# A change to a kernel

A Trainium2 kernel in Tile for eight cores. Each change is traced through the code before it is run; then its result is given, and at the end why.

## The inputs

From the reference program:

~~~python
kernel_name = 'mk_conv_preact_d2_conv_nchw512_13c884'
~~~

The reference program's inputs, by name, type and shape, before any split over the cores:

~~~text
x: bfloat16 [8, 512, 32, 32]
L0_conv_cv1_w: bfloat16 [512, 512, 1, 1]
L0_conv_cv1_bn: bfloat16 [4, 512]
L0_conv_cv2_w: bfloat16 [512, 1024, 1, 1]
L0_conv_cv2_bn: bfloat16 [4, 512]
L0_conv_m_cv1_w: bfloat16 [2, 256, 256, 3, 3]
L0_conv_m_cv1_bn: bfloat16 [2, 4, 256]
L0_conv_m_qkv_w: bfloat16 [2, 768, 256, 1, 1]
L0_conv_m_rw: bfloat16 [2, 1, 4, 64, 1, 32]
L0_conv_m_rh: bfloat16 [2, 1, 4, 64, 32, 1]
L0_conv_m_cv2_w: bfloat16 [2, 256, 256, 1, 1]
L0_conv_m_cv2_bn: bfloat16 [2, 4, 256]
L1_conv_conv_w: bfloat16 [512, 32, 3, 3]
L1_conv_bn1_gamma: bfloat16 [512]
L1_conv_bn1_beta: bfloat16 [512]
L1_conv_bn2_gamma: bfloat16 [512]
L1_conv_bn2_beta: bfloat16 [512]
L1_conv_prelu_a: bfloat16 [512]
~~~

## The kernel

This version passes the check below.

~~~python
from concourse import mybir
from concourse.libnrt import PhysicalAddress
from concourse.replica_groups import get_dma_mask_from_physical, logical_to_physical_core_id
import concourse.bass as bass
dt = mybir.dt
AF = mybir.ActivationFunctionType
ALU = mybir.AluOpType
AX = mybir.AxisListType
ET = mybir.EngineType
F32, F16, BF, I32 = dt.float32, dt.float16, dt.bfloat16, dt.int32
GROUPS = [list(range(8))]
def input_shard_spec():
    return {"x": (("core_a", "core_b", "hbm"), None, None, None)}
def kernel(tc, ins, outs):
    nc = tc.nc
    V, S, G, T, SY = nc.vector, nc.scalar, nc.gpsimd, nc.tensor, nc.sync
    out = outs[0]
    x_in = ins["x"]
    from contextlib import ExitStack
    with ExitStack() as es:
        pool = es.enter_context(tc.sbuf_pool(name="sb", bufs=1))
        work = es.enter_context(tc.sbuf_pool(name="wk", bufs=2))
        pph = ExitStack()
        pp = pph.enter_context(tc.psum_pool(name="ps", bufs=2))
        phase = ExitStack()
        ppool = phase.enter_context(tc.sbuf_pool(name="ph", bufs=1))
        def sb(shape, d, name):
            return pool.tile(shape, d, name=name)
        def pb(shape, d, name):
            return ppool.tile(shape, d, name=name)
        def mm(shape=(128, 512), d=F32, name="mm"):
            return pp.tile(list(shape), d, name=name, tag="mm")
        def big(name="big"):
            return pp.tile([128, 2, 512], F32, name=name, tag="S")
        manual = ExitStack()
        manual.enter_context(tc.manual_schedule(engines={ET.Pool}))
        xb = [sb([128, 1024], BF, f"xb{c}") for c in range(4)]
        xv = x_in[:, :, :, :].rearrange("o (c p) h w -> c p (o h w)", p=128)
        for c in range(4):
            (SY if c % 2 == 0 else S).dma_start(out=xb[c][:], in_=xv[c])
        cv1n = pb([128, 4, 512], BF, "cv1n")
        idb = sb([128, 128], BF, "idb")
        idh = sb([128, 128], F16, "idh")
        G.memset(idb[:], 0.0)
        G.affine_select(out=idb[:], in_=idb[:], pattern=[[-1, 128]], compare_op=ALU.not_equal, fill=1.0, base=0, channel_multiplier=1)
        g16 = sb([128, 128], F32, "g16")
        G.memset(g16[:], 1.0 / 16)
        G.affine_select(out=g16[:], in_=g16[:], pattern=[[-16, 8], [0, 16]], compare_op=ALU.is_ge, fill=0.0, base=0, channel_multiplier=1)
        G.affine_select(out=g16[:], in_=g16[:], pattern=[[16, 8], [0, 16]], compare_op=ALU.is_ge, fill=0.0, base=15, channel_multiplier=-1)
        ones = sb([128, 1], F32, "ones")
        G.memset(ones[:], 1.0)
        pw = sb([128, 16], F32, "pw")
        G.memset(pw[:], -0.5)
        ph5 = sb([128, 16], F32, "ph5")
        G.memset(ph5[:], 0.5)
        pm = sb([128, 2], F32, "pm")
        G.memset(pm[:, 0:1], -0.5)
        G.memset(pm[:, 1:2], -1.0)
        prm = sb([21, 512], BF, "prm")
        mcn = [pb([128, 2, 256 * 9], BF, f"mcn{i}") for i in range(2)]
        qkn = [pb([128, 6, 256], BF, f"qkn{i}") for i in range(2)]
        m2n = [pb([128, 2, 256], BF, f"m2n{i}") for i in range(2)]
        rwn = [pb([128, 2, 32], BF, f"rwn{i}") for i in range(2)]
        rhn = [pb([128, 2, 32], BF, f"rhn{i}") for i in range(2)]
        cv2n = pb([128, 4, 1024], BF, "cv2n")
        l1n = sb([128, 4, 288], BF, "l1n")
        SY.dma_start(out=cv1n[:], in_=ins["L0_conv_cv1_w"][:, :, :, :].rearrange("(b p) c h w -> p b (c h w)", p=128))
        G.dma_start(out=prm[0:4, :], in_=ins["L0_conv_cv1_bn"][:, :])
        G.dma_start(out=prm[4:8, :], in_=ins["L0_conv_cv2_bn"][:, :])
        G.dma_start(out=prm[8:16, 0:256], in_=ins["L0_conv_m_cv1_bn"][:, :, :].rearrange("i r c -> (i r) c"))
        G.dma_start(out=prm[8:16, 256:512], in_=ins["L0_conv_m_cv2_bn"][:, :, :].rearrange("i r c -> (i r) c"))
        for k, nm in enumerate(["bn1_gamma", "bn1_beta", "bn2_gamma", "bn2_beta", "prelu_a"]):
            G.dma_start(out=prm[16 + k:17 + k, :], in_=ins["L1_conv_" + nm][:].rearrange("(o c) -> o c", o=1))
        mv_ = ins["L0_conv_m_cv1_w"][:, :, :, :, :].rearrange("i (b p) c h w -> i b p (c h w)", p=128)
        for i in range(2):
            for b in range(2):
                (S if i == 0 and b == 1 else SY).dma_start(out=mcn[i][:, b, :], in_=mv_[i, b])
            SY.dma_start(out=qkn[i][:], in_=ins["L0_conv_m_qkv_w"][i].rearrange("(b p) c h w -> p b (c h w)", p=128))
            SY.dma_start(out=rwn[i][:], in_=ins["L0_conv_m_rw"][i].rearrange("o (b e) d h w -> (e d) b (o h w)", b=2))
            SY.dma_start(out=rhn[i][:], in_=ins["L0_conv_m_rh"][i].rearrange("o (b e) d h w -> (e d) b (o h w)", b=2))
            SY.dma_start(out=m2n[i][:], in_=ins["L0_conv_m_cv2_w"][i].rearrange("(b p) c h w -> p b (c h w)", p=128))
        SY.dma_start(out=cv2n[:], in_=ins["L0_conv_cv2_w"][:, :, :, :].rearrange("(b p) c h w -> p b (c h w)", p=128))
        SY.dma_start(out=l1n[:], in_=ins["L1_conv_conv_w"][:, :, :, :].rearrange("(b p) c h w -> p b (c h w)", p=128))
        V.tensor_copy(idh[:], idb[:])
        def rsqrt(dst, v, n):
            G.tensor_tensor(dst, v, pw[:, 0:n], ALU.pow)
        def chan_stats(dst, src_halves, name):
            st = work.tile([128, 2, 6], F32, name=name + "st", tag=name + "st")
            for k, s_ in enumerate(src_halves):
                V.bn_stats(st[:, k, :], s_)
            V.bn_aggr(dst, st[:].rearrange("p a b -> p (a b)"))
        cnt = [0]
        def evac(dst, src, eng=None):
            if eng == "act":
                S.copy(dst, src)
            else:
                V.tensor_copy(dst, src)
        def transposes(dst, srcs, ident=None, d=BF, eng=None):
            n = len(srcs)
            p = mm((128, 8, 128), d, name="tp")
            for k, s_ in enumerate(srcs):
                T.transpose(p[:, k, :], s_, (ident or idb)[:])
            evac(dst, p[:, 0:n, :].rearrange("p a b -> p (a b)"), eng)
        cv1T = pb([128, 4, 512], BF, "cv1T")
        def prep_cv1(half, eng):
            p = mm((128, 8, 128), BF, name="tp")
            for kb in range(4):
                for q in range(2):
                    T.transpose(p[:, kb * 2 + q, :], cv1n[:, half * 2 + q, kb * 128:(kb + 1) * 128], idb[:])
            evac(cv1T[:, :, half * 256:(half + 1) * 256], p[:].rearrange("p (a b) c -> p a (b c)", a=4), eng)
        def silu(dst, ps, blk, st, add=None, uact=False, x=False):
            sc, bi = SC[:, blk, st:st + 1], BI[:, blk, st:st + 1]
            shp = [128] + list(ps.shape[1:])
            t = work.tile(shp, F32, name="slt", tag="slt", bufs=2)
            u = work.tile(shp, F32, name="slu", tag="slu", bufs=2)
            S.activation(t[:], ps, AF.Tanh, scale=sc, bias=bi)
            if uact:
                S.activation(u[:], ps, AF.Identity, scale=sc, bias=bi)
            else:
                V.tensor_scalar(u[:], ps, sc, bi, ALU.mult, ALU.add)
            if add is None:
                V.scalar_tensor_tensor(dst, t[:], 1.0, u[:], ALU.add, ALU.mult)
            else:
                w = work.tile(shp, F16, name="slw", tag="slw", bufs=2)
                V.scalar_tensor_tensor(w[:], t[:], 1.0, u[:], ALU.add, ALU.mult)
                V.tensor_tensor(dst, w[:], add, ALU.add)
        mcT = [pb([128, 18, 256], BF, f"mcT{i}") for i in range(2)]
        qkT = [pb([128, 2, 768], BF, f"qkT{i}") for i in range(2)]
        m2T = [pb([128, 2, 256], BF, f"m2T{i}") for i in range(2)]
        rr = [pb([128, 2, 32, 32], F16, f"rr{i}") for i in range(2)]
        def conv_parts(i, engs):
            nat = mcn[i][:].rearrange("p b (c t) -> p b c t", t=9)
            fs = []
            for n, q0 in enumerate(range(0, 18, 4)):
                qs = range(q0, min(18, q0 + 4))
                def f(qs=qs, n=n):
                    transposes(mcT[i][:, qs[0]:qs[-1] + 1, :].rearrange("p a b -> p (a b)"),
                               [nat[:, mb, (q // 9) * 128:(q // 9 + 1) * 128, q % 9] for q in qs for mb in range(2)], eng=engs[n % len(engs)])
                fs.append((0.55, f))
            return fs
        def rest_parts(i, eng=None):
            def fq(kb):
                transposes(qkT[i][:, kb, :], [qkn[i][:, mb, kb * 128:(kb + 1) * 128] for mb in range(6)], eng=eng)
            def fm():
                transposes(m2T[i][:].rearrange("p a b -> p (a b)"), [m2n[i][:, mb, kb * 128:(kb + 1) * 128] for kb in range(2) for mb in range(2)], eng=eng)
            return [(0.4, lambda: fq(0)), (0.4, lambda: fq(1)), (0.3, fm)]
        def rr_sum(i, e=None):
            for b in range(2):
                (e or G).tensor_tensor(rr[i][:, b], rwn[i][:, b, :].rearrange("p (o w) -> p o w", o=1).to_broadcast([128, 32, 32]),
                                rhn[i][:, b, :].rearrange("p (h o) -> p h o", o=1).to_broadcast([128, 32, 32]), ALU.add)
        mv = sb([128, 4, 3], F32, "mv")
        rsum = sb([128, 2], F32, "rsum")
        junk = work.tile([128, 1024], BF, name="junk", tag="pt", bufs=3)
        S.activation(junk[:], xb[3][:], AF.Square, accum_out=rsum[:, 1:2])
        junk = work.tile([128, 1024], BF, name="junk", tag="pt", bufs=3)
        S.activation(junk[:], xb[3][:], AF.Copy, accum_out=rsum[:, 0:1])
        for c in range(3):
            chan_stats(mv[:, c, 0:2], [xb[c][:, 0:512], xb[c][:, 512:1024]], "gs")
        V.tensor_scalar(mv[:, 3, 0:2], rsum[:], 1.0 / 1024, None, ALU.mult)
        sqm = sb([128, 3, 1], F32, "sqm")
        V.tensor_tensor(sqm[:], mv[:, 0:3, 0:1], mv[:, 0:3, 0:1], ALU.mult)
        V.tensor_tensor(mv[:, 0:3, 1:2], mv[:, 0:3, 1:2], sqm[:], ALU.add)
        gp = mm((128, 4, 3), name="gp")
        T.matmul(gp[:, :, 0:2], lhsT=g16[:], rhs=mv[:, :, 0:2], start=True, stop=True)
        gm = sb([128, 4, 2], F32, "gm")
        V.tensor_copy(gm[:], gp[:, :, 0:2])
        gv = sb([128, 4], F32, "gv")
        V.tensor_tensor(gv[:], gm[:, :, 0], gm[:, :, 0], ALU.mult)
        V.tensor_tensor(gv[:], gm[:, :, 1], gv[:], ALU.subtract)
        V.tensor_scalar(gv[:], gv[:], 0.0, 1e-5, ALU.max, ALU.add)
        gr = sb([128, 4], F32, "gr")
        rsqrt(gr[:], gv[:], 4)
        gb = sb([128, 4], F32, "gb")
        V.scalar_tensor_tensor(gb[:], gm[:, :, 0], -1.0, gr[:], ALU.mult, ALU.mult)
        hx = pb([128, 4, 1024], F16, "hx")
        for hf in range(2):
            for c in range(4):
                sl = slice(hf * 512, (hf + 1) * 512)
                if c == 3:
                    S.activation(hx[:, c, sl], xb[c][:, sl], AF.Identity, scale=gr[:, c:c + 1], bias=gb[:, c:c + 1])
                else:
                    V.tensor_scalar(hx[:, c, sl], xb[c][:, sl], gr[:, c:c + 1], gb[:, c:c + 1], ALU.mult, ALU.add)
        prep_cv1(1, "act")
        ppt = mm((128, 4, 32), BF, name="ppt")
        for b in range(4):
            T.transpose(ppt[:, b, 0:21], prm[:, b * 128:(b + 1) * 128], idb[0:21, 0:21])
        PT = sb([128, 4, 21], F32, "PT")
        V.tensor_copy(PT[:], ppt[:, :, 0:21])
        bnv = PT[:, :, 0:16].rearrange("p b (s r) -> p b s r", r=4)
        vv = sb([128, 4, 4], F32, "vv")
        V.tensor_scalar(vv[:], bnv[:, :, :, 3], 1e-3, None, ALU.add)
        SC = sb([128, 4, 4], F32, "SC")
        G.tensor_tensor(SC[:, :, 0], vv[:, :, 0], pw[:, 0:4], ALU.pow)
        G.tensor_tensor(SC[:, :, 1:4], vv[:, :, 1:4], pw[:, 0:12].rearrange("p (a b) -> p a b", a=4), ALU.pow)
        BI = sb([128, 4, 4], F32, "BI")
        V.scalar_tensor_tensor(SC[:], SC[:], 0.5, bnv[:, :, :, 0], ALU.mult, ALU.mult)
        V.tensor_tensor(vv[:], bnv[:, :, :, 2], SC[:], ALU.mult)
        V.scalar_tensor_tensor(BI[:], bnv[:, :, :, 1], 0.5, vv[:], ALU.mult, ALU.subtract)
        c0 = conv_parts(0, ["act", None])
        r0 = rest_parts(0, "act")
        for _, f in c0:
            f()
        y0 = sb([128, 2, 2, 512], F16, "y0")
        yp = [sb([128, 2, 34, 34], F16, f"yp{k}") for k in range(2)]
        y3 = sb([128, 2, 2, 512], F16, "y3")
        for k in range(2):
            G.memset(yp[k][:, :, 0, :], 0.0)
            G.memset(yp[k][:, :, 33, :], 0.0)
            G.memset(yp[k][:, :, 1:33, 0:1], 0.0)
            G.memset(yp[k][:, :, 1:33, 33:34], 0.0)
        def win(t, b, r0, n, dy=1, dx=1):
            return t[:, b, r0 + dy:r0 + dy + n, dx:dx + 32]
        def rows(t, b, hf, dy=1, dx=1):
            return win(t, b, hf * 16, 16, dy, dx)
        def r32(ap):
            return ap.rearrange("p (r w) -> p r w", w=32)
        def cv1(mb, hf, ps):
            for kb in range(4):
                T.matmul(ps, lhsT=cv1T[:, kb, mb * 128:(mb + 1) * 128], rhs=hx[:, kb, hf * 512:(hf + 1) * 512], start=kb == 0, stop=kb == 3)
            if mb < 2:
                silu(y0[:, mb, hf, :], ps, mb, 0)
            else:
                silu(rows(yp[0], mb - 2, hf), r32(ps), mb, 0)
        for mb in (2, 3):
            ps = big("c1")
            for hf in range(2):
                cv1(mb, hf, ps[:, hf, :])
        z = pb([128, 2, 1024], F16, "z")
        qt = pb([128, 2, 1024], F16, "qt")
        kt = pb([128, 2, 1024], F16, "kt")
        vt = pb([128, 8, 4, 65], F16, "vt")
        G.memset(vt[:, :, :, 64:65], 1.0)
        on = pb([128, 8, 256], F16, "on")
        oT = pb([128, 2, 1024], F16, "oT")
        den = sb([128, 2, 32], F32, "den")
        def conv_group(i, mb, ps, r0, n):
            k = 0
            for kb in range(2):
                for tp in range(9):
                    T.matmul(ps, lhsT=mcT[i][:, kb * 9 + tp, mb * 128:(mb + 1) * 128],
                             rhs=win(yp[i], kb, r0, n, tp // 3, tp % 3), start=k == 0, stop=k == 17)
                    k += 1
            silu(z[:, mb, r0 * 32:(r0 + n) * 32], ps, mb, 2 + i)
        def q_half(i, b, hf):
            ps = mm(name="q")
            for kb in range(2):
                T.matmul(ps[:], lhsT=qkT[i][:, kb, b * 128:(b + 1) * 128], rhs=z[:, kb, hf * 512:(hf + 1) * 512], start=kb == 0, stop=kb == 1)
            S.copy(qt[:, b, hf * 512:(hf + 1) * 512], ps[:])
        def k_half(i, b, hf):
            ps = mm(name="k")
            for kb in range(2):
                T.matmul(ps[:], lhsT=qkT[i][:, kb, 256 + b * 128:256 + (b + 1) * 128], rhs=z[:, kb, hf * 512:(hf + 1) * 512], start=kb == 0, stop=kb == 1)
            V.tensor_tensor(kt[:, b, hf * 512:(hf + 1) * 512], ps[:], rr[i][:, b, hf * 16:(hf + 1) * 16, :].rearrange("p a b -> p (a b)"), ALU.add)
        def v_pair(i, jp):
            ps = mm((128, 2, 256), name="vps")
            for e in range(2):
                jb = jp * 2 + e
                for kb in range(2):
                    T.matmul(ps[:, e, :], lhsT=z[:, kb, jb * 128:(jb + 1) * 128], rhs=qkT[i][:, kb, 512:768], start=kb == 0, stop=kb == 1)
            V.tensor_copy(vt[:, jp * 2:jp * 2 + 2, :, 0:64], ps[:].rearrange("p e (h d) -> p e h d", h=4))
        def conv_top(i):
            for mb in range(2):
                ps = big("cva")
                conv_group(i, mb, ps[:, 0, 0:480], 0, 15)
        def conv_rest(i):
            ps = [big("cvb") for mb in range(2)]
            for mb in range(2):
                conv_group(i, mb, ps[mb][:, 0, 0:256], 15, 8)
            conv_group(i, 0, ps[0][:, 1, 0:288], 23, 9)
            for b in range(2):
                k_half(i, b, 0)
                q_half(i, b, 0)
            conv_group(i, 1, ps[1][:, 1, 0:288], 23, 9)
            v_pair(i, 0)
            v_pair(i, 1)
        fillers = []
        credit = [0.0]
        def fill(amount):
            credit[0] += amount
            while fillers and credit[0] >= 0:
                c_, f = fillers.pop(0)
                credit[0] -= c_
                f()
            if not fillers:
                credit[0] = min(credit[0], 0.0)
        def normalize(i, ih, b, o):
            for e in range(2):
                h = b * 2 + e
                oc = work.tile([128, 4, 65], F32, name="oc", tag="oc", bufs=2)
                V.tensor_copy(oc[:], o[e][:])
                dsl = den[:, i, ih * 16 + h * 4:ih * 16 + h * 4 + 4]
                G.tensor_copy(dsl, oc[:, :, 64])
                rc = work.tile([128, 4], F32, name="rc", tag="rc")
                V.reciprocal(rc[:], oc[:, :, 64])
                V.tensor_tensor(on[:, ih * 4:ih * 4 + 4, h * 64:(h + 1) * 64], oc[:, :, 0:64],
                                rc[:].rearrange("p (a o) -> p a o", o=1).to_broadcast([128, 4, 64]), ALU.mult)
        def back(i, ih, c):
            p = mm((128, 4, 128), F16, name="otp")
            for k in range(4):
                T.transpose(p[:, k, :], on[:, ih * 4 + k, c * 128:(c + 1) * 128], idh[:])
            V.tensor_copy(oT[:, c, ih * 512:(ih + 1) * 512], p[:].rearrange("p a b -> p (a b)"))
        def m2(i, ih, mb):
            ps = mm(name="m2")
            for kb in range(2):
                T.matmul(ps[:], lhsT=m2T[i][:, kb, mb * 128:(mb + 1) * 128], rhs=oT[:, kb, ih * 512:(ih + 1) * 512], start=kb == 0, stop=kb == 1)
            dst = rows(yp[1], mb, ih) if i == 0 else r32(y3[:, mb, ih, :])
            silu(dst, r32(ps[:]), 2 + mb, 2 + i, add=rows(yp[i], mb, ih))
        def attention(i, hooks):
            steps = [(ih, b, jb) for ih in range(2) for b in range(2) for jb in range(8)]
            pend = []
            o = {}
            for t in range(len(steps) + 1):
                if t < len(steps):
                    ih, b, jb = steps[t]
                    s_ = big("s")
                    for e in range(2):
                        T.matmul(s_[:, e, :], lhsT=kt[e * 64:(e + 1) * 64, b, jb * 128:(jb + 1) * 128],
                                 rhs=qt[e * 64:(e + 1) * 64, b, ih * 512:(ih + 1) * 512], start=True, stop=True)
                    p = work.tile([128, 2, 512], BF, name="pt", tag="pt", bufs=3)
                    S.activation(p[:], s_[:], AF.Exp, scale=0.125)
                    pend.append(p)
                for f in hooks.get(t, []):
                    f()
                if t:
                    ih, b, jb = steps[t - 1]
                    p = pend.pop(0)
                    if jb == 0:
                        o = [pp.tile([128, 4, 65], F32, name=f"o{e}", tag="o") for e in range(2)]
                    for e in range(2):
                        for ib in range(4):
                            T.matmul(o[e][:, ib, :], lhsT=p[:, e, ib * 128:(ib + 1) * 128], rhs=vt[:, jb, b * 2 + e, :],
                                     start=jb == 0 and ib == 0, stop=jb == 7 and ib == 3, skip_group_check=True)
                    if jb == 7:
                        normalize(i, ih, b, o)
                if t < len(steps):
                    fill(0.37)
        def exact(i, ih, b):
            for e in range(2):
                h = b * 2 + e
                for ib in range(ih * 4, ih * 4 + 4):
                    s_ = big("s")
                    for jh in range(2):
                        T.matmul(s_[:, jh, :], lhsT=qt[e * 64:(e + 1) * 64, b, ib * 128:(ib + 1) * 128],
                                 rhs=kt[e * 64:(e + 1) * 64, b, jh * 512:(jh + 1) * 512], start=True, stop=True)
                    mx = work.tile([128, 2], F32, name="mx", tag="mx")
                    V.tensor_reduce(mx[:, 0:1], s_[:].rearrange("p a b -> p (a b)"), axis=AX.X, op=ALU.max)
                    V.tensor_scalar(mx[:, 1:2], mx[:, 0:1], -0.125, None, ALU.mult)
                    p = work.tile([128, 8, 128], F16, name="pe", tag="pe", bufs=1)
                    sm = work.tile([128, 2], F32, name="sm", tag="sm")
                    S.activation(p[:].rearrange("p a b -> p (a b)"), s_[:].rearrange("p a b -> p (a b)"), AF.Exp, scale=0.125, bias=mx[:, 1:2], accum_out=sm[:, 0:1])
                    V.reciprocal(sm[:, 1:2], sm[:, 0:1])
                    tp = mm((128, 8, 128), F16, name="ptp")
                    for jb in range(8):
                        T.transpose(tp[:, jb, :], p[:, jb, :], idh[:])
                    pT = work.tile([128, 8, 128], F16, name="peT", tag="peT", bufs=1)
                    V.tensor_copy(pT[:], tp[:])
                    o = pp.tile([128, 65], F32, name="oe", tag="o")
                    for jb in range(8):
                        T.matmul(o[:], lhsT=pT[:, jb, :], rhs=vt[:, jb, h, :], start=jb == 0, stop=jb == 7)
                    V.tensor_scalar(on[:, ib, h * 64:(h + 1) * 64], o[:, 0:64], sm[:, 1:2], None, ALU.mult)
        def slow_block(i):
            conv_top(i)
            conv_rest(i)
            for b in range(2):
                k_half(i, b, 1)
                q_half(i, b, 1)
            v_pair(i, 2)
            v_pair(i, 3)
            for ih in range(2):
                for b in range(2):
                    exact(i, ih, b)
                for c in range(2):
                    back(i, ih, c)
                for mb in range(2):
                    m2(i, ih, mb)
        sw = sb([128, 4, 1], F32, "sw")
        eps2 = sb([128, 4, 1], F32, "eps2")
        wm = sb([128, 4, 2], F32, "wm")
        wab = sb([128, 4, 1], F32, "wab")
        bdT = [sb([128, 9, 128], BF, f"bdT{cb}") for cb in range(4)]
        bds = [pb([128, 9, 128], BF, f"bd{cb}") for cb in range(2)]
        def l1_stats(cb):
            st = work.tile([128, 6], F32, name="wst", tag="wst")
            V.bn_stats(st[:], l1n[:, cb, :])
            V.bn_aggr(wm[:, cb, :], st[:])
            wc = work.tile([128, 288], F32, name="wc", tag="wc", bufs=1)
            V.tensor_scalar(wc[:], l1n[:, cb, :], wm[:, cb, 0:1], None, ALU.subtract)
            V.tensor_reduce(wab[:, cb, :], wc[:], axis=AX.X, op=ALU.add, apply_absolute_value=True)
            bd = bds[cb % 2]
            if cb < 2:
                G.memset(bd[:], 0.0)
            w3 = l1n[:, cb, :].rearrange("p (c t) -> p t c", t=9)
            lt = work.tile([128, 9, 32], F32, name="lt", tag="lt", bufs=1)
            V.tensor_scalar(lt[:], w3, 0.0, None, ALU.is_lt)
            for g in range(4):
                gs = slice(g * 32, (g + 1) * 32)
                V.scalar_tensor_tensor(bd[gs, :, gs], w3[gs], 0.0, lt[gs], ALU.is_gt, ALU.subtract)
        def l1_t(cb, t0, t1):
            transposes(bdT[cb][:, t0:t1, :].rearrange("p a b -> p (a b)"), [bds[cb % 2][:, t, :] for t in range(t0, t1)])
        def l1_fin():
            V.tensor_scalar(wm[:, :, 1:2], wm[:, :, 1:2], 288.0 / 287.0, None, ALU.mult)
            V.tensor_tensor(sw[:], wab[:], wab[:], ALU.mult)
            V.reciprocal(sw[:], sw[:])
            V.scalar_tensor_tensor(eps2[:], sw[:], 1e-5 * 288.0 * 288.0, wm[:, :, 1:2], ALU.mult, ALU.mult)
        l1_parts = []
        for cb in range(4):
            l1_parts += [(0.0, lambda cb=cb: l1_stats(cb)), (0.35, lambda cb=cb: l1_t(cb, 0, 5)), (0.3, lambda cb=cb: l1_t(cb, 5, 9))]
        l1_parts.append((0.0, l1_fin))
        cv2s = cv2n[:].bitcast(F16)
        cv2T = sb([128, 8, 512], F16, "cv2T")
        BIh = sb([128, 4], F16, "BIh")
        def cv2_scale(mb):
            if mb == 0:
                V.tensor_copy(BIh[:], BI[:, :, 1])
            V.tensor_scalar(cv2s[:, mb, :], cv2n[:, mb, :], SC[:, mb, 1:2], None, ALU.mult)
        def cv2_t(kb):
            transposes(cv2T[:, kb:kb + 2, :].rearrange("p a b -> p (a b)"),
                       [cv2s[:, mb, (kb + q) * 128:(kb + q + 1) * 128] for q in range(2) for mb in range(4)], idh, F16)
        def yin(kb, hf):
            if kb < 2:
                return y0[:, kb, hf, :]
            if kb < 6:
                return rows(yp[kb // 2 - 1], kb % 2, hf)
            return y3[:, kb - 6, hf, :]
        c2p = sb([128, 1, 1024], F16, "c2p")
        def cv2_part(c, hf):
            ps = mm(name="c2p")
            for kb in range(6):
                T.matmul(ps[:], lhsT=cv2T[:, kb, c * 128:(c + 1) * 128], rhs=yin(kb, hf), start=kb == 0, stop=kb == 5)
            V.tensor_scalar(c2p[:, c, hf * 512:(hf + 1) * 512], ps[:], BI[:, c, 1:2], None, ALU.add)
        def cv1_y0(mb, hf):
            ps = mm(name="c1b")
            cv1(mb, hf, ps[:])
        sg = [sb([128, 34, 34], BF, f"sgn{c}") for c in range(4)]
        conv_top(0)
        for _, f in r0:
            f()
        rr_sum(0, V)
        conv_rest(0)
        fillers += [(0.0, lambda: prep_cv1(0, None))] + [(1.05, lambda mb=mb, hf=hf: cv1_y0(mb, hf)) for mb in range(2) for hf in range(2)]
        fillers += conv_parts(1, [None])
        fillers += rest_parts(1) + [(0, lambda: rr_sum(1))] + [(0.0, lambda mb=mb: cv2_scale(mb)) for mb in range(4)] + [(0.55, lambda kb=kb: cv2_t(kb)) for kb in range(0, 8, 2)] + l1_parts
        def hooks(i):
            return {
                0: [lambda: k_half(i, 0, 1)],
                1: [lambda: v_pair(i, 2)],
                2: [lambda: v_pair(i, 3)],
                4: [lambda: k_half(i, 1, 1)],
                10: [lambda: q_half(i, 0, 1)],
                12: [lambda: q_half(i, 1, 1)],
                18: [lambda: back(i, 0, 0)],
                19: [lambda: back(i, 0, 1)],
                21: [lambda: m2(i, 0, 0)],
                22: [lambda: m2(i, 0, 1)],
            }
        attention(0, hooks(0))
        for c in range(4):
            G.memset(sg[c][:, 0, :], 0.0)
            G.memset(sg[c][:, 33, :], 0.0)
            G.memset(sg[c][:, 1:33, 0:1], 0.0)
            G.memset(sg[c][:, 1:33, 33:34], 0.0)
        back(0, 1, 0)
        conv_ps = big("cva")
        conv_group(1, 0, conv_ps[:, 0, 0:480], 0, 15)
        back(0, 1, 1)
        m2(0, 1, 0)
        m2(0, 1, 1)
        conv_group(1, 1, conv_ps[:, 1, 0:480], 0, 15)
        conv_rest(1)
        fillers += [(1.6, lambda c=c, hf=hf: cv2_part(c, hf)) for c in range(1) for hf in range(2)]
        attention(1, hooks(1))
        for c in range(2):
            back(1, 1, c)
        for mb in range(2):
            m2(1, 1, mb)
        while fillers:
            fillers.pop(0)[1]()
        ok = sb([128, 2, 32], F32, "ok")
        ok2 = sb([128, 2, 32], F32, "ok2")
        oks = sb([128, 1], F32, "oks")
        V.tensor_scalar(ok[:], den[:], 1e-24, None, ALU.is_ge)
        V.tensor_scalar(ok2[:], den[:], 1e30, None, ALU.is_le)
        V.tensor_tensor(ok[:], ok[:], ok2[:], ALU.mult)
        V.tensor_reduce(oks[:], ok[:].rearrange("p a b -> p (a b)"), axis=AX.X, op=ALU.add)
        okp = mm((1, 1), name="okp")
        T.matmul(okp[:], lhsT=oks[:], rhs=ones[:], start=True, stop=True)
        fl = sb([1, 1], I32, "fl")
        V.tensor_scalar(fl[:], okp[:], -1.0, float(128 * 64), ALU.mult, ALU.add)
        manual.close()
        rv = nc.values_load(fl[0:1, 0:1], min_val=0, max_val=128 * 64)
        with tc.If(rv != 0):
            slow_block(0)
            slow_block(1)
            for hf in range(2):
                cv2_part(0, hf)
        phase.close()
        pph.close()
        tp_ = es.enter_context(tc.psum_pool(name="pt", bufs=3))
        def tbig(name):
            return tp_.tile([128, 2, 512], F32, name=name, tag="T")
        tpool = es.enter_context(tc.sbuf_pool(name="tl", bufs=1))
        def tb(shape, d, name):
            return tpool.tile(shape, d, name=name)
        x2 = [tb([128, 1024], F32, f"x2_{c}") for c in range(4)]
        h0 = [tb([128, 1024], F16, f"h0_{c}") for c in range(4)]
        xq = [tb([128, 1024], F16, f"xq_{c}") for c in range(4)]
        yo = [tb([128, 1024], BF, f"yo_{c}") for c in range(4)]
        s1 = [sb([128, 2], F32, f"s1_{c}") for c in range(4)]
        a1 = [sb([128, 8, 2], F32, f"a1_{c}") for c in range(4)]
        s2 = [sb([128, 2], F32, f"s2_{c}") for c in range(4)]
        a2 = [sb([128, 8, 2], F32, f"a2_{c}") for c in range(4)]
        rs = [tb([128, 8, 1024], BF, f"rs_{c}") for c in range(4)]
        KK = [sb([128, 32], F32, f"kk{c}") for c in range(4)]
        KB = [sb([128, 32], F32, f"kb{c}") for c in range(4)]
        psb = [None] * 4
        ov = out[:, :, :, :].rearrange("r (c p) h w -> c p r (h w)", p=128)
        eng = {ET.PE, ET.Activation, ET.DVE, ET.Pool}
        with tc.collective(replica_groups=GROUPS, shared_outs=[t[:] for t in a1 + a2 + rs], sems=12) as cc, tc.manual_schedule(engines=eng):
            st1 = [work.tile([128, 2, 6], F32, name="xst", tag="xst", bufs=4) for c in range(4)]
            st2 = [work.tile([128, 2, 6], F32, name="bst", tag="bst", bufs=4) for c in range(4)]
            psa = [None] * 4
            ta = {}
            def A_pe(c):
                ps = psa[c] = tbig("c2")
                for hf in range(2):
                    ks = (6, 7) if c == 0 else range(8)
                    T.matmul(ps[:, hf, :], lhsT=idh[:], rhs=c2p[:, 0, hf * 512:(hf + 1) * 512] if c == 0 else BIh[:, c:c + 1].to_broadcast([128, 512]), start=True, stop=False)
                    for kb in ks:
                        T.matmul(ps[:, hf, :], lhsT=cv2T[:, kb, c * 128:(c + 1) * 128], rhs=yin(kb, hf), start=False, stop=kb == 7)
            def A_act(c):
                for hf in range(2):
                    t = ta[c, hf] = tpool.tile([128, 512], F32, name="ta", tag="ta", bufs=4)
                    S.activation(t[:], psa[c][:, hf, :], AF.Tanh)
            def xs(c, hf):
                return x2[c][:, hf * 512:(hf + 1) * 512]
            def A_stt(c, hf):
                V.scalar_tensor_tensor(xs(c, hf), ta[c, hf][:], 1.0, psa[c][:, hf, :], ALU.add, ALU.mult)
            def A_add(c, hf, e):
                e.tensor_tensor(xs(c, hf), xs(c, hf), xb[c][:, hf * 512:(hf + 1) * 512], ALU.add)
            def A_bn(c, hf):
                V.bn_stats(st1[c][:, hf, :], xs(c, hf))
            def A_s1(c):
                k = KK[c]
                V.bn_aggr(k[:, 0:2], st1[c][:].rearrange("p a b -> p (a b)"))
                V.scalar_tensor_tensor(k[:, 20:21], k[:, 0:1], k[:, 0:1], k[:, 1:2], ALU.mult, ALU.add)
                V.tensor_scalar(k[:, 21:22], k[:, 0:1], -1.0, None, ALU.mult)
                V.tensor_copy(k[:, 22:23], k[:, 0:1])
                gp = tp_.tile([128, 3], F32, name="gp2", tag="g", bufs=2)
                T.matmul(gp[:], lhsT=g16[:], rhs=k[:, 20:23], start=True, stop=True)
                return gp
            def A_s2(c, gp):
                k = KK[c]
                V.tensor_copy(k[:, 4:7], gp[:])
                V.scalar_tensor_tensor(k[:, 7:8], k[:, 6:7], k[:, 5:6], k[:, 4:5], ALU.mult, ALU.add)
                V.tensor_scalar(k[:, 10:11], k[:, 7:8], 0.0, 1e-5, ALU.max, ALU.add)
                G.tensor_tensor(k[:, 12:13], k[:, 10:11], pw[:, 0:1], ALU.pow)
                V.tensor_tensor(k[:, 14:15], k[:, 0:1], k[:, 5:6], ALU.add)
                V.reciprocal(k[:, 13:14], k[:, 10:11])
                V.scalar_tensor_tensor(k[:, 15:16], k[:, 14:15], k[:, 14:15], k[:, 1:2], ALU.mult, ALU.add)
                V.tensor_tensor(s1[c][:, 1:2], k[:, 15:16], k[:, 13:14], ALU.mult)
            def A_s3(c):
                k = KK[c]
                V.tensor_tensor(s1[c][:, 0:1], k[:, 14:15], k[:, 12:13], ALU.mult)
                cc.remote_dma_broadcast_einops(a1[c][:], s1[c][:], remote_sem=cc.sems[c], repeat="R p f -> S p R f")
                V.tensor_tensor(k[:, 16:17], k[:, 5:6], k[:, 12:13], ALU.mult)
                V.tensor_tensor(k[:, 17:18], PT[:, c, 16:17], k[:, 12:13], ALU.mult)
                V.tensor_scalar(k[:, 19:20], k[:, 12:13], 1.0, None, ALU.add)
                V.tensor_tensor(k[:, 18:19], PT[:, c, 16:17], k[:, 16:17], ALU.mult)
            def B_h(c):
                k = KK[c]
                S.activation(h0[c][:], x2[c][:], AF.Identity, scale=k[:, 12:13], bias=k[:, 16:17])
            def B_q(c):
                k = KK[c]
                S.activation(xq[c][:], x2[c][:], AF.Identity, scale=k[:, 19:20], bias=k[:, 16:17])
            def B_s1(c):
                k, q = KK[c], KB[c]
                cc.wait_inc(cc.sems[c], 16, acquire=[a1[c][:]])
                V.tensor_reduce(q[:, 0:2], a1[c][:].rearrange("p r f -> p f r"), axis=AX.X, op=ALU.add)
                V.scalar_tensor_tensor(q[:, 2:3], q[:, 0:1], -1.0 / 64, q[:, 0:1], ALU.mult, ALU.mult)
                V.tensor_scalar(q[:, 3:4], q[:, 1:2], 0.125, 1e-5, ALU.mult, ALU.add)
                V.tensor_tensor(q[:, 4:5], q[:, 3:4], q[:, 2:3], ALU.add)
                V.tensor_scalar(q[:, 4:5], q[:, 4:5], 1e-5, None, ALU.max)
                G.tensor_tensor(q[:, 5:6], q[:, 4:5], ph5[:, 0:1], ALU.pow)
                V.scalar_tensor_tensor(q[:, 6:7], q[:, 0:1], -0.125, PT[:, c, 16:17], ALU.mult, ALU.mult)
                V.tensor_tensor(q[:, 6:7], q[:, 6:7], k[:, 18:19], ALU.add)
            def B_s2(c):
                k, q = KK[c], KB[c]
                V.scalar_tensor_tensor(q[:, 7:8], q[:, 5:6], PT[:, c, 17:18], q[:, 6:7], ALU.mult, ALU.add)
                S.activation(sg[c][:, 1:18, 1:33], r32(x2[c][:, 0:544]), AF.Sign, scale=k[:, 17:18], bias=q[:, 7:8])
                S.activation(sg[c][:, 18:33, 1:33], r32(x2[c][:, 544:1024]), AF.Sign, scale=k[:, 17:18], bias=q[:, 7:8])
            def B_pe(c):
                ps = psb[c] = tbig("bc")
                for hf in range(2):
                    for tp in range(9):
                        T.matmul(ps[:, hf, :], lhsT=bdT[c][:, tp, :], rhs=sg[c][:, hf * 16 + tp // 3:hf * 16 + tp // 3 + 16, tp % 3:tp % 3 + 32], start=tp == 0, stop=tp == 8)
            def B_bn(c, hf):
                V.bn_stats(st2[c][:, hf, :], psb[c][:, hf, :])
            def B_s3(c):
                q = KB[c]
                V.bn_aggr(q[:, 8:10], st2[c][:].rearrange("p a b -> p (a b)"))
                V.tensor_copy(s2[c][:, 0:1], q[:, 8:9])
                V.scalar_tensor_tensor(s2[c][:, 1:2], q[:, 8:9], q[:, 8:9], q[:, 9:10], ALU.mult, ALU.add)
                cc.remote_dma_broadcast_einops(a2[c][:], s2[c][:], remote_sem=cc.sems[4 + c], repeat="R p f -> S p R f")
                V.tensor_scalar(q[:, 17:18], PT[:, c, 20:21], -1.0, None, ALU.add)
            def C_s1(c):
                q = KB[c]
                cc.wait_inc(cc.sems[4 + c], 16, acquire=[a2[c][:]])
                V.tensor_reduce(q[:, 10:12], a2[c][:].rearrange("p r f -> p f r"), axis=AX.X, op=ALU.add)
                V.scalar_tensor_tensor(q[:, 12:13], q[:, 10:11], -1.0 / 64, q[:, 10:11], ALU.mult, ALU.mult)
                V.tensor_scalar(q[:, 16:17], q[:, 10:11], -0.125, None, ALU.mult)
                V.scalar_tensor_tensor(q[:, 13:14], q[:, 11:12], 0.125, q[:, 12:13], ALU.mult, ALU.add)
                V.tensor_scalar(q[:, 14:15], q[:, 13:14], 0.0, eps2[:, c, :], ALU.max, ALU.add)
                G.tensor_tensor(q[:, 15:16], q[:, 14:15], pw[:, 0:1], ALU.pow)
            def C_s2(c):
                q = KB[c]
                V.tensor_tensor(q[:, 18:19], q[:, 15:16], PT[:, c, 18:19], ALU.mult)
                V.scalar_tensor_tensor(q[:, 19:20], q[:, 18:19], q[:, 16:17], PT[:, c, 19:20], ALU.mult, ALU.add)
            ea = {}
            def C_act(c):
                q = KB[c]
                for hf in range(2):
                    e_ = ea[c, hf] = tpool.tile([128, 512], F16, name="e_", tag="e_", bufs=4)
                    S.activation(e_[:], psb[c][:, hf, :], AF.Identity, scale=q[:, 18:19], bias=q[:, 19:20])
            def C_el(c, hf):
                q = KB[c]
                sl = slice(hf * 512, (hf + 1) * 512)
                e_ = ea[c, hf]
                hh = tpool.tile([128, 512], F16, name="hh", tag="hh", bufs=2)
                g_ = tpool.tile([128, 512], F16, name="g_", tag="g_", bufs=2)
                V.tensor_tensor(hh[:], e_[:], h0[c][:, sl], ALU.add)
                V.tensor_tensor(g_[:], e_[:], xq[c][:, sl], ALU.add)
                V.tensor_scalar(hh[:], hh[:], 0.0, q[:, 17:18], ALU.min, ALU.mult)
                V.tensor_tensor(yo[c][:, sl], g_[:], hh[:], ALU.add)
            def C_send(c):
                for arm in tc.SwitchCoreId([ET.Pool], n=128):
                    rank = arm.logical % 8
                    ph = logical_to_physical_core_id(arm.logical - rank, 0, trn_type="TRN2")
                    pa = PhysicalAddress.from_phys(ph)
                    mask = get_dma_mask_from_physical(arm.pa.phys, ph)
                    cc.remote_dma(rs[c][:, rank, :], yo[c][:], remote_sem=cc.sems[8 + c], pid=pa.pnc, routing_id=pa.rid, dma_engine_mask=mask)
            A_pe(0)
            A_act(0)
            A_pe(1)
            A_act(1)
            A_stt(0, 0)
            A_add(0, 0, G)
            A_stt(0, 1)
            A_add(0, 1, V)
            A_bn(0, 1)
            A_bn(0, 0)
            gp = A_s1(0)
            A_pe(2)
            A_stt(1, 0)
            A_add(1, 0, G)
            A_s2(0, gp)
            A_stt(1, 1)
            A_s3(0)
            A_add(1, 1, V)
            B_h(0)
            B_s1(0)
            A_bn(1, 1)
            B_s2(0)
            A_act(2)
            B_pe(0)
            A_bn(1, 0)
            gp = A_s1(1)
            A_stt(2, 0)
            A_add(2, 0, G)
            A_s2(1, gp)
            A_stt(2, 1)
            A_s3(1)
            A_add(2, 1, G)
            B_q(0)
            A_bn(2, 0)
            B_s1(1)
            A_bn(2, 1)
            B_s2(1)
            A_pe(3)
            B_bn(0, 0)
            A_act(3)
            B_bn(0, 1)
            B_s3(0)
            B_pe(1)
            gp = A_s1(2)
            A_stt(3, 0)
            A_add(3, 0, G)
            C_s1(0)
            A_stt(3, 1)
            C_s2(0)
            C_act(0)
            A_s2(2, gp)
            C_el(0, 0)
            A_s3(2)
            C_el(0, 1)
            C_send(0)
            A_add(3, 1, G)
            B_h(1)
            B_q(1)
            B_s1(2)
            A_bn(3, 0)
            B_s2(2)
            B_bn(1, 0)
            B_bn(1, 1)
            B_s3(1)
            B_pe(2)
            A_bn(3, 1)
            gp = A_s1(3)
            C_s1(1)
            A_s2(3, gp)
            C_s2(1)
            C_act(1)
            A_s3(3)
            C_el(1, 0)
            C_el(1, 1)
            C_send(1)
            B_h(2)
            B_q(2)
            B_s1(3)
            B_s2(3)
            B_pe(3)
            B_bn(2, 0)
            B_bn(2, 1)
            B_s3(2)
            B_h(3)
            B_q(3)
            C_s1(2)
            C_s2(2)
            C_act(2)
            C_el(2, 0)
            C_el(2, 1)
            C_send(2)
            B_bn(3, 0)
            B_bn(3, 1)
            B_s3(3)
            C_s1(3)
            C_s2(3)
            C_act(3)
            C_el(3, 0)
            C_el(3, 1)
            C_send(3)
            for arm in tc.SwitchCoreId([ET.Pool, ET.SP], n=128):
                if arm.logical % 8 == 0:
                    ph = arm.pa.phys
                    n = 0
                    for r in range(8):
                        src = logical_to_physical_core_id(arm.logical + r, 0, trn_type="TRN2")
                        n += bin(get_dma_mask_from_physical(src, ph)).count("1")
                    for c in range(4):
                        cc.wait_inc(cc.sems[8 + c], n, acquire=[rs[c][:]])
                        SY.dma_start(out=ov[c], in_=rs[c][:])
~~~

## The check

Each version is built for the chip and then run in the instruction-level simulator with its race detector on. The run must end, and the outputs must be finite and agree with the reference within bounds. A version can fail by a data race, a semaphore race, a deadlock, NaN or inf, wrong values, a read of memory that it has not written, or a refusal by the build. The simulator fills memory that was never written with NaN and refuses most reads of bytes that still belong to an earlier tile. Tile gives a tile its slot at its first write; tiles of one tag take their slots in the order in which the code first writes them, while other ready work may be reordered; a deadlock over slots is found when the kernel is built.

## Change 1, to the kernel above

~~~diff
--- before.py
+++ after.py
@@ -33,7 +33,7 @@
         def big(name="big"):
             return pp.tile([128, 2, 512], F32, name=name, tag="S")
         manual = ExitStack()
-        manual.enter_context(tc.manual_schedule(engines={ET.Pool}))
+        manual.enter_context(tc.manual_schedule(engines={ET.PE, ET.Activation, ET.DVE, ET.Pool}))
         xb = [sb([128, 1024], BF, f"xb{c}") for c in range(4)]
         xv = x_in[:, :, :, :].rearrange("o (c p) h w -> c p (o h w)", p=128)
         for c in range(4):
@@ -148,6 +148,13 @@
             for b in range(2):
                 (e or G).tensor_tensor(rr[i][:, b], rwn[i][:, b, :].rearrange("p (o w) -> p o w", o=1).to_broadcast([128, 32, 32]),
                                 rhn[i][:, b, :].rearrange("p (h o) -> p h o", o=1).to_broadcast([128, 32, 32]), ALU.add)
+        y0 = sb([128, 2, 2, 512], F16, "y0")
+        yp = [sb([128, 2, 34, 34], F16, f"yp{k}") for k in range(2)]
+        for k in range(1):
+            G.memset(yp[k][:, :, 0, :], 0.0)
+            G.memset(yp[k][:, :, 33, :], 0.0)
+            G.memset(yp[k][:, :, 1:33, 0:1], 0.0)
+            G.memset(yp[k][:, :, 1:33, 33:34], 0.0)
         mv = sb([128, 4, 3], F32, "mv")
         rsum = sb([128, 2], F32, "rsum")
         junk = work.tile([128, 1024], BF, name="junk", tag="pt", bufs=3)
@@ -190,24 +197,19 @@
         vv = sb([128, 4, 4], F32, "vv")
         V.tensor_scalar(vv[:], bnv[:, :, :, 3], 1e-3, None, ALU.add)
         SC = sb([128, 4, 4], F32, "SC")
-        G.tensor_tensor(SC[:, :, 0], vv[:, :, 0], pw[:, 0:4], ALU.pow)
-        G.tensor_tensor(SC[:, :, 1:4], vv[:, :, 1:4], pw[:, 0:12].rearrange("p (a b) -> p a b", a=4), ALU.pow)
         BI = sb([128, 4, 4], F32, "BI")
-        V.scalar_tensor_tensor(SC[:], SC[:], 0.5, bnv[:, :, :, 0], ALU.mult, ALU.mult)
-        V.tensor_tensor(vv[:], bnv[:, :, :, 2], SC[:], ALU.mult)
-        V.scalar_tensor_tensor(BI[:], bnv[:, :, :, 1], 0.5, vv[:], ALU.mult, ALU.subtract)
+        def bn_pow(sl, n):
+            G.tensor_tensor(SC[:, :, sl], vv[:, :, sl], pw[:, 0:4 * n].rearrange("p (a b) -> p a b", a=4), ALU.pow)
+        def bn_cols(sl):
+            V.scalar_tensor_tensor(SC[:, :, sl], SC[:, :, sl], 0.5, bnv[:, :, sl, 0], ALU.mult, ALU.mult)
+            V.tensor_tensor(vv[:, :, sl], bnv[:, :, sl, 2], SC[:, :, sl], ALU.mult)
+            V.scalar_tensor_tensor(BI[:, :, sl], bnv[:, :, sl, 1], 0.5, vv[:, :, sl], ALU.mult, ALU.subtract)
+        bn_pow(slice(0, 1), 1)
+        bn_pow(slice(1, 4), 3)
+        bn_cols(slice(0, 1))
         c0 = conv_parts(0, ["act", None])
         r0 = rest_parts(0, "act")
-        for _, f in c0:
-            f()
-        y0 = sb([128, 2, 2, 512], F16, "y0")
-        yp = [sb([128, 2, 34, 34], F16, f"yp{k}") for k in range(2)]
         y3 = sb([128, 2, 2, 512], F16, "y3")
-        for k in range(2):
-            G.memset(yp[k][:, :, 0, :], 0.0)
-            G.memset(yp[k][:, :, 33, :], 0.0)
-            G.memset(yp[k][:, :, 1:33, 0:1], 0.0)
-            G.memset(yp[k][:, :, 1:33, 33:34], 0.0)
         def win(t, b, r0, n, dy=1, dx=1):
             return t[:, b, r0 + dy:r0 + dy + n, dx:dx + 32]
         def rows(t, b, hf, dy=1, dx=1):
@@ -221,15 +223,26 @@
                 silu(y0[:, mb, hf, :], ps, mb, 0)
             else:
                 silu(rows(yp[0], mb - 2, hf), r32(ps), mb, 0)
-        for mb in (2, 3):
-            ps = big("c1")
-            for hf in range(2):
-                cv1(mb, hf, ps[:, hf, :])
+        pc1 = [big("c1") for mb in range(2)]
+        cv1(2, 0, pc1[0][:, 0, :])
+        cv1(3, 0, pc1[1][:, 0, :])
+        bn_cols(slice(1, 4))
+        c0[0][1]()
+        cv1(2, 1, pc1[0][:, 1, :])
+        c0[1][1]()
+        cv1(3, 1, pc1[1][:, 1, :])
+        for _, f in c0[2:]:
+            f()
         z = pb([128, 2, 1024], F16, "z")
         qt = pb([128, 2, 1024], F16, "qt")
         kt = pb([128, 2, 1024], F16, "kt")
         vt = pb([128, 8, 4, 65], F16, "vt")
         G.memset(vt[:, :, :, 64:65], 1.0)
+        for k in range(1, 2):
+            G.memset(yp[k][:, :, 0, :], 0.0)
+            G.memset(yp[k][:, :, 33, :], 0.0)
+            G.memset(yp[k][:, :, 1:33, 0:1], 0.0)
+            G.memset(yp[k][:, :, 1:33, 33:34], 0.0)
         on = pb([128, 8, 256], F16, "on")
         oT = pb([128, 2, 1024], F16, "oT")
         den = sb([128, 2, 32], F32, "den")
@@ -319,7 +332,8 @@
                     p = work.tile([128, 2, 512], BF, name="pt", tag="pt", bufs=3)
                     S.activation(p[:], s_[:], AF.Exp, scale=0.125)
                     pend.append(p)
-                for f in hooks.get(t, []):
+                for c_, f in hooks.get(t, []):
+                    credit[0] -= c_
                     f()
                 if t:
                     ih, b, jb = steps[t - 1]
@@ -433,27 +447,32 @@
             cv1(mb, hf, ps[:])
         sg = [sb([128, 34, 34], BF, f"sgn{c}") for c in range(4)]
         conv_top(0)
+        rr_sum(0, V)
         for _, f in r0:
             f()
-        rr_sum(0, V)
         conv_rest(0)
-        fillers += [(0.0, lambda: prep_cv1(0, None))] + [(1.05, lambda mb=mb, hf=hf: cv1_y0(mb, hf)) for mb in range(2) for hf in range(2)]
-        fillers += conv_parts(1, [None])
-        fillers += rest_parts(1) + [(0, lambda: rr_sum(1))] + [(0.0, lambda mb=mb: cv2_scale(mb)) for mb in range(4)] + [(0.55, lambda kb=kb: cv2_t(kb)) for kb in range(0, 8, 2)] + l1_parts
+        fillers += conv_parts(1, [None]) + rest_parts(1) + [(0, lambda: rr_sum(1))]
+        need = len(fillers)
+        fillers += [(0.55, lambda: prep_cv1(0, None))] + [(1.05, lambda mb=mb, hf=hf: cv1_y0(mb, hf)) for mb in range(2) for hf in range(2)]
+        fillers += [(0.0, lambda mb=mb: cv2_scale(mb)) for mb in range(4)] + [(0.55, lambda kb=kb: cv2_t(kb)) for kb in range(0, 8, 2)] + l1_parts
+        total = len(fillers)
         def hooks(i):
             return {
-                0: [lambda: k_half(i, 0, 1)],
-                1: [lambda: v_pair(i, 2)],
-                2: [lambda: v_pair(i, 3)],
-                4: [lambda: k_half(i, 1, 1)],
-                10: [lambda: q_half(i, 0, 1)],
-                12: [lambda: q_half(i, 1, 1)],
-                18: [lambda: back(i, 0, 0)],
-                19: [lambda: back(i, 0, 1)],
-                21: [lambda: m2(i, 0, 0)],
-                22: [lambda: m2(i, 0, 1)],
+                0: [(0.53, lambda: k_half(i, 0, 1))],
+                1: [(1.05, lambda: v_pair(i, 2))],
+                2: [(1.05, lambda: v_pair(i, 3))],
+                4: [(0.53, lambda: k_half(i, 1, 1))],
+                10: [(0.53, lambda: q_half(i, 0, 1))],
+                12: [(0.53, lambda: q_half(i, 1, 1))],
+                18: [(0.26, lambda: back(i, 0, 0))],
+                19: [(0.26, lambda: back(i, 0, 1))],
+                21: [(0.53, lambda: m2(i, 0, 0))],
+                22: [(0.53, lambda: m2(i, 0, 1))],
             }
         attention(0, hooks(0))
+        while total - len(fillers) < need:
+            fillers.pop(0)[1]()
+        credit[0] = 0.0
         for c in range(4):
             G.memset(sg[c][:, 0, :], 0.0)
             G.memset(sg[c][:, 33, :], 0.0)
~~~

### Trace

1. The diff, in order:
 - `manual_schedule` grows from Pool to PE, Activation, DVE and Pool for the whole first phase.
 - `y0`, `yp` and the four border memsets of `yp[0]` move ahead of the group statistics.
 - The two `ALU.pow` calls become `bn_pow`. The three Vector lines become `bn_cols(sl)`, called for column 0, and later for columns 1:4.
 - The `cv1` loop becomes two live `big("c1")` tiles (tag "S") with `c0` parts (tag "mm") between them.
 - The `yp[1]` border memsets move after the `vt` memset.
 - Hooks become (cost, f) pairs that lower `credit[0]`.
 - `rr_sum(0, V)` runs before `r0`.
 - Fillers are reordered, with `need`, `total`, a flush loop and a credit reset after `attention(0)`.

2. Manual order on four engines. Can an engine stand before an instruction that needs a later one on that engine? Data dependencies point backwards in the text, so only slots can close a cycle: a tile whose first write precedes the last access of the tile holding its slot. The PSUM tags and the main work tags are followed below.

3. PSUM size: "mm" is 1 bank x 2 ([128,8,128] BF is 2048 B), "S" is 2 banks x 2, and "o" is 1 x 2. That gives 2+4+2 = 8 banks, unchanged.

4. Tag "S", 2 slots. `pc1[0]` and `pc1[1]` take both; their last readers are the silus of `cv1(2,1,...)` and `cv1(3,1,...)`.
 - No `big` is first written between them, since `c0` uses "mm". Next, `conv_top(0)` takes one per mb, each finished in its own `conv_group`.
 - `conv_rest(0)` takes two and ends both inside the function, where `k_half`, `q_half` and `v_pair` use "mm".
 - `attention(0)`, t=0, 1, ..., 31: each `s_` ends at its own Exp, so t=2 waits on Exp 0, earlier in Activation's order.
 - After `attention(0)`, `conv_ps` holds one slot through `m2(0,1,1)` (tag "mm"). It ends at `conv_group(1,1,...)`, before `conv_rest(1)` takes two. No cycle.

5. Tag "mm", 2 slots. `gp`, `ppt`, every `tp`, `q`, `k`, `vps`, `otp`, `m2`, `c1b` and `c2p` is filled and emptied inside one function. A third tile waits on an evacuation already issued. `okp` is read at once by the `fl` line. Closed.

6. Tag "o", 2 slots: both are written at jb=0 and read by `normalize` at jb=7. The next pair starts one step later, at t=9, 17 and 25. Tag "pt", 3 slots: at step t, `pend` holds p(t-1) and p(t); t=31 is the same, and t=32 only pops. The two `junk` tiles are over by then. "slt", "slu", "slw", "oc" and "rc" end locally. No slot cycle is left.

7. PSUM bank sharing in the new cv1 order. `cv1(2,1, pc1[0][:, 1, :])` writes while silu may still read `pc1[0][:, 0, :]`. One hf is 512 fp32 = 2048 B, so these are different banks, and the Trainium skill page on PSUM allows engines on different banks at once. Each bank's group has its own start at kb=0, so the bits cleared belong to that bank alone. The Activation and DVE reads of one bank inside silu are ordered by Tile's bank tracking.

8. Batch-norm columns. `bn_pow(slice(0,1),1)`: output [128,4,1], `pw[:, 0:4]` to [128,4,1]. `bn_pow(slice(1,4),3)`: [128,4,3] with `pw[:, 0:12]`; `pw` has 16 columns. These are SBUF operands on Pool, legal.
 - `bn_cols` for 0:1 gives `bnv[:, :, 0:1, 0]` = [128,4,1]; it overwrites `vv` column 0 after Pool's read of column 0, a tracked write after read. Pool's second pow reads columns 1:4, disjoint bytes.
 - Does any silu use a column before it is final? `cv1` uses st=0, done before. `conv_group` and `m2` use 2+i and `cv2_scale` uses 1; all come after `bn_cols(slice(1, 4))`. `BIh` copies `BI[:, :, 1]` inside `cv2_scale(0)`, also after. Closed.

9. Weights and padding. `cv1` for mb 2,3 reads `cv1T` columns 256:512, written by `prep_cv1(1, "act")` earlier. All five `c0` parts run before `conv_top(0)`: index 0, index 1, then 2 to 4, covering q 0..17.
 - `yp[0]` borders are written before `conv_top(0)`. `yp[1]` borders come before `attention(0)`, so before `m2(0,0,*)` and `conv_group(1,...)`. Rows 0 and 33 and columns 0 and 33 are all covered for both k.
 - `rr[0]` is summed before `k_half(0,0,0)`, from `rwn`/`rhn` whose loads are earlier.

10. Fillers. `conv_parts(1)` gives 5, `rest_parts(1)` 3 and `rr_sum` 1, so `need` = 9. Then prep 1, y0 4, scale 4, cv2_t 4 and l1 13: `total` = 35.
 - If k were popped in `attention(0)`, `total - len(fillers)` = k, and the loop pops until 9. So `mcT[1]`, `qkT[1]`, `m2T[1]` and `rr[1]` are written before their first readers, whatever the credit did. `cv2_part` entries are appended only after that loop.

11. Can the later remainder read something overwritten? `prep_cv1(0)` reads `cv1n` and `cv1_y0` reads `hx`; both have own names in a bufs=1 pool that closes after everything, and nobody rewrites them. The order stays FIFO: prep, then `cv1_y0`, then `cv2_t`, `l1_parts`, then `cv2_part(0, hf)`. So `y0` and `cv2T` are written before `c2p`. `cv2_part` reads `yp[1]` rows of half 1, written by `m2(0,1,*)` before `attention(1)`. In `l1_parts`, `l1_stats(2)` rewrites `bds[0]` after `l1_t(0,5,9)`, with the order kept. The `while fillers` loop drains all before the tail.

12. Hooks. Every entry is now a pair and the consumer unpacks pairs; the default `[]` is fine. Timing of data is the same: `k_half(i,0,1)` at t=0 before jb=4 at t=4; `v_pair(i,2)` at t=1 before the step that consumes jb=4; `q_half(i,0,1)` at t=10 before t=16; `q_half(i,1,1)` at 12 before 24; `back` at 18 and 19, after `normalize` of ih=0, b=1 at t=16. Hook costs sum to 5.80 against 32 x 0.37 = 11.84, which moves fillers only.

13. Leaving the manual block: `manual.close()` still stands before `values_load` and `tc.If`, outside any fixed order. Activation's and Pool's DMAs in the block write tiles used once, so none waits on a later instruction. The collective phase has no changed line, and its inputs (such as `c2p`, `bdT`, `eps2`, `BIh` and the borders of `sg`) are complete by then.

14. Forecast: the riskiest new access is the pair of live "S" tiles under strict PE order. It is closed by `c0[0][1]()` and `c0[1][1]()` using only "mm" and by the last silus of both tiles preceding `conv_top(0)`. The deferred level-1 weights are closed by `while total - len(fillers) < need`. No failure is found, so a pass is expected, with residual doubt over the wider manual order.

Verdict before the run: it passes the check (chance of passing: 88 in 100).

### Result

The version passed the check.

## Why change 1 passed

A near version read memory that it had not written, or went out of bounds:

~~~text
concourse.bass_interp.WorkerFailure: Worker process crashed during simulation: 1 (exit code 1), 2 (exit code 1), 3 (exit code 1), 4 (exit code 1), 5 (exit code 1), 6 (exit code 1), 7 (exit code 1), 8 (exit code 1)
Worker 1 raised RuntimeError: Attempt to read data for sbuf tensor mcT1_176 (id: 33) accessed memory that's uninitialized
(The other workers' errors are in this exception's `raised`, and on stderr.)
~~~

From that version to this one:

~~~diff
--- before.py
+++ after.py
@@ -452,7 +452,9 @@
             f()
         conv_rest(0)
-        fillers += [(0.0, lambda: prep_cv1(0, None))] + [(1.05, lambda mb=mb, hf=hf: cv1_y0(mb, hf)) for mb in range(2) for hf in range(2)]
-        fillers += conv_parts(1, [None])
-        fillers += rest_parts(1) + [(0, lambda: rr_sum(1))] + [(0.0, lambda mb=mb: cv2_scale(mb)) for mb in range(4)] + [(0.55, lambda kb=kb: cv2_t(kb)) for kb in range(0, 8, 2)] + l1_parts
+        fillers += conv_parts(1, [None]) + rest_parts(1) + [(0, lambda: rr_sum(1))]
+        need = len(fillers)
+        fillers += [(0.55, lambda: prep_cv1(0, None))] + [(1.05, lambda mb=mb, hf=hf: cv1_y0(mb, hf)) for mb in range(2) for hf in range(2)]
+        fillers += [(0.0, lambda mb=mb: cv2_scale(mb)) for mb in range(4)] + [(0.55, lambda kb=kb: cv2_t(kb)) for kb in range(0, 8, 2)] + l1_parts
+        total = len(fillers)
         def hooks(i):
             return {
@@ -469,4 +471,7 @@
             }
         attention(0, hooks(0))
+        while total - len(fillers) < need:
+            fillers.pop(0)[1]()
+        credit[0] = 0.0
         for c in range(4):
             G.memset(sg[c][:, 0, :], 0.0)
~~~

The order most easily broke at `conv_group(1, 0, ...)`, which follows `attention(0, hooks(0))` with only the `sg` memsets and `back(0, 1, 0)` between, and which reads all 18 slices of `mcT[1]`. Those slices are written only by fillers, and `credit[0] -= c_` now charges the hooks to the same account. `fill(0.37)` runs 32 times and adds 11.84. The hooks take 5.80, which leaves 6.04. An item is popped once the cost ahead of it is covered.

In the near version the `cv1_y0` entries (4.20) come first. The five conv parts then have 4.20, 4.75, 5.30, 5.85 and 6.40 ahead of them, so the fifth, which writes slices 16 and 17, is not popped. The message names `mcT1` as uninitialized. The reading instruction is not named; likely it is the matmul of `conv_group(1, 0, ...)` with kb=1, tp=7.

Here `fillers += conv_parts(1, [None]) + rest_parts(1) + ...` comes first, and the ninth item has only 3.85 ahead of it. All nine are issued inside `attention(0)`. The loop `while total - len(fillers) < need` holds this for any costs, but by this count pops nothing here. The kernel before the change had no hook charge, so 11.84 covered the 8.05 ahead of `rr_sum(1)`.

The deciding rule, that a writer must be issued before its reader, comes from the message and the code.

The trace in hindsight. Step 10 decided it: "the loop pops until 9" holds `mcT[1]`, `qkT[1]`, `m2T[1]` and `rr[1]` ahead of their readers. Its `need` of 9 and `total` of 35 recount correctly, as do 5.80 and 11.84 in step 12. The trace never subtracted them to see how many items are popped: 12, so the loop is an idle guard in this version, and the new filler order already suffices.

Step 11 is false in "a bufs=1 pool that closes after everything": `phase.close()` stands before the collective phase. The fillers are drained before it, so the reads are still safe.

The pass settles the doubt over the wider manual order for the build and the simulator; a chip run is not run.

To carry over. When work that writes weights is issued from a credit-driven queue and the charges change, sum the credit up to the first reader and count which items are popped by then. Look for a flush or a queue order that guarantees those writers.
